# A change to a kernel

A Trainium2 kernel in raw Bass. Each change is traced through the code before it is run; then its result is given, and at the end why.

## The inputs

The reference program's inputs, by name, type and shape:

~~~text
x: float32 [4, 512, 256]
cond_1024: float32 [4, 256]
L0_cond_adaln_mamba_w: float32 [256, 768]
L0_cond_adaln_mamba_b: float32 [768]
L0_cond_adaln_mlp_w: float32 [256, 768]
L0_cond_adaln_mlp_b: float32 [768]
L0_cond_mlp_w1: float32 [256, 512]
L0_cond_mlp_w2: float32 [256, 512]
L0_cond_mlp_w3: float32 [512, 256]
L0_cond_fwd_in_w: float32 [256, 1024]
L0_cond_fwd_xproj_w: float32 [512, 640]
L0_cond_fwd_dt_bias: float32 [512]
L0_cond_fwd_A_log: float32 [512, 64]
L0_cond_fwd_D: float32 [512]
L0_cond_fwd_out_w: float32 [512, 256]
L0_cond_bwd_in_w: float32 [256, 1024]
L0_cond_bwd_xproj_w: float32 [512, 640]
L0_cond_bwd_dt_bias: float32 [512]
L0_cond_bwd_A_log: float32 [512, 64]
L0_cond_bwd_D: float32 [512]
L0_cond_bwd_out_w: float32 [512, 256]
L1_cond_mat_qkv_w: float32 [768, 256]
L1_cond_q_bias: float32 [256]
L1_cond_v_bias: float32 [256]
L1_cond_scale_mul: float32 [1, 16, 1, 1]
L1_cond_proj_w: float32 [256, 256]
L1_cond_proj_b: float32 [256]
L1_cond_ada_w: float32 [1536, 256]
L1_cond_ada_b: float32 [1536]
L1_cond_fc1_w: float32 [1024, 256]
L1_cond_fc1_b: float32 [1024]
L1_cond_fc2_w: float32 [256, 1024]
L1_cond_fc2_b: float32 [256]
~~~

## The kernel

This version passes the check below. Parts that the changes do not touch are left out, as marked.

~~~python
from contextlib import ExitStack
import concourse.bass as bass
from concourse import mybir
F32 = mybir.dt.float32
BF16 = mybir.dt.bfloat16
ALU = mybir.AluOpType
ACT = mybir.ActivationFunctionType
AX = mybir.AxisListType
P = 128
B = 4
L = 512
D = 256
DI = 512
NS = 64
HID = 512
FF = 1024
H = 16
HD = D // H
TT = L // P
KD = D // P
KI = DI // P
KH = HID // P
KF = FF // P
LANE = 32
HG = P // LANE
NG = H // HG
STEPS = TT * NG
UNITS = TT * H
LEAD = 31
LEAD_BANKS = 6
S_BANKS = 3
T_BANKS = HG
S_STEP = 3
PERIODS = UNITS // HG
S_PERIODS = (UNITS - LEAD) // S_STEP
Q_MAX_PERIOD = {HG * g - 2: g for g in range(1, NG)}
LANES_PERIOD = {HG * (g + 1) + 1: g for g in range(NG - 1)}
TURN_PERIODS = sorted(list(Q_MAX_PERIOD) + list(LANES_PERIOD)) + [PERIODS]
PAIR = 2
PAIRS = KI // PAIR
ROWS = 4
TURNS = NS // ROWS
HALF = ROWS // 2
SLOTS = 2
STATES = 3
DIAGS = 4
PRODUCT_AT = (3, 8, 13, 18, 24, 26, 28, 36, 41)
GROUP = 8
GROUPS = NS // GROUP
PITCH = P + 1
BATCH_ROWS = 2 * NS
TILE_CREDIT = SLOTS * KI
SUM_CREDIT = STATES * KI
WEIGH_CREDIT = HALF * PAIRS + 1
LN_BANK = 6
O_BANK = 4
O_LOW_BANK = 2
O_LOW_PERIOD = 12
Y_TURN_AT = (56, 57, 58, 59)
Y_COPY_AT = (57, 58, 59, 60)
PROJECT_AT = (60, 61, 62, 63)
V_BANK = 2
OUT_BANK = 4
FC1_BANKS = (4, 5, 0, 1, 2, 3, 6, 7)
FC1_TURN_AT = {0: 2, 2: 3}
KEEP = 2
MLP_BANKS = ((4, 5), (0, 1), (2, 3), (6, 7))
MLP_TURN_AT = {0: 2, 1: 3}
OUT_GATE_AT = (10, 22, 50, 58)
QK_BANK = 4
TURN_BANK = 6
LATE_TURN_AT = {1: 1, 4: 2, 7: 3}
INFLOW_BANKS = 2
GUEST_BANK = 2
SUM_LAG = 2 * KI + 2
DT_CAP = 30.0
IN_AT = (0, 1, 2, 4, 6, 8, 9, 10, 12, 13, 14, 15, 17, 18, 19, 20)
SKIP_AT = (3, 5, 7, 11)
TANH_AT = (4, 6, 10, 12, 15, 17, 20, 22)
TANH_REST_AT = (5, 7, 11, 13, 16, 18, 20, 23)
C_AT = (21, 22, 23, 24)
C_COPY_AT = 26
C_COPY_REST_AT = 27
DT_AT = ((26, 27, 28, 29), (32, 33, 34, 35), (36, 37, 38, 39), (40, 41, 42, 43))
DT_CAP_AT = (30, 36, 40, 44)
DT_CAP_REST_AT = (31, 37, 41, 45)
DT_EXP_AT = (32, 38, 42, 46)
DT_LOG_AT = (33, 39, 43, 47)
DT_READY_AT = (33, 39, 43, 47)
DT_READY_REST_AT = (34, 39, 43, 48)
DTX_AT = (34, 40, 44, 48)
B_TOK_AT = 30
B_COPY_AT = 31
DTX_TURN_AT = (49, 50, 52, 53)
DTX_COPY_AT = (51, 52, 54, 55)
AHEAD_STATS_AT = (2, 3, 8, 9)
AHEAD_AGGR_AT = 14
AHEAD_VAR_AT = 16
AHEAD_POWER_AT = 17
AHEAD_NORM_AT = (19, 23, 27, 31)
AHEAD_TURN_AT = (57, 58)
AHEAD_SHIFT_AT = (59, 60)
EPS_MAMBA = 1e-5
EPS_LN = 1e-6
EPS_NORM = 1e-12
MAX_SCALE_MUL = 4.605170185988092
SHIFT, SCALE = 0, 1
GATE_MAMBA, GATE_MLP, GAMMA1, GAMMA2 = range(4)
Q_BIAS, V_BIAS, PROJ_B, FC2_B = range(4)
INPUTS = {
# ... lines 111 to 132 left out
def build(nc, inp, out):
    ctx = ExitStack()
    with ctx:
        def sb(name, shape, dtype=F32):
            return ctx.enter_context(nc.sbuf_tensor(name, shape, dtype))
        def sem(name):
            return ctx.enter_context(nc.semaphore(name))
# ... lines 140 to 168 left out
        x_in = sb("x_in", [P, TT, D])
# ... lines 170 to 182 left out
        x_ssm, x_mlp = [part[:, 2 * i:2 * i + 2, :].rearrange("p r l -> p (r l)").rearrange("p (t d) -> p t d", d=D) for i in range(2)]
        x_att = x_ssm
        x_out = x_mlp
# ... lines 186 to 194 left out
        c_spill = nc.dram_tensor("c_spill", [2 * B, TURNS, 2, HALF * L], F32).ap()
        gate_spill = nc.dram_tensor("gate_spill", [B, 4 * D], F32).ap()
# ... lines 197 to 206 left out
        diag_ring = nc.dram_tensor("diag_ring", [2 * GROUP, P * PITCH], F32).ap()
# ... lines 208 to 228 left out
        o_t = state[:, 2:2 + KD, :]
# ... lines 230 to 232 left out
        banks = [ctx.enter_context(nc.psum_tensor(f"bank{i}", [P, 512], F32))[:] for i in range(8)]
# ... lines 234 to 274 left out
        ln_ready = sem("ln_ready")
# ... lines 276 to 352 left out
        neg_ready = sem("neg_ready")
        q_max_turned = sem("q_max_turned")
        q_max_ready = sem("q_max_ready")
        scores_t_mm = sem("scores_t_mm")
        probs_t_ready = sem("probs_t_ready")
        pv_mm = sem("pv_mm")
        lanes_ready = sem("lanes_ready")
        lanes_turned = sem("lanes_turned")
        sum_inv_ready = sem("sum_inv_ready")
        o_ready = sem("o_ready")
        o_turned = sem("o_turned")
        o_t_low = sem("o_t_low")
        o_t_high = sem("o_t_high")
        pads_zero = sem("pads_zero")
        fc1_mm = sem("fc1_mm")
        fc1_ready = sem("fc1_ready")
        SSM = ["dt_b", "a_log", "d_skip", "out_w"]
        REST = ["w3", "qkv_w", "row_b", "scale_mul", "proj_w", "fc1_b"]
        home = dict(cond=cond[:], mod_b=mod_b[:], gate_w=gate_w, dt_b=dt_b[:], a_log=a_log[:],
                    d_skip=d_skip[:], out_w=out_w[:], w3=w3[:], qkv_w=qkv_w[:], row_b=row_b[:], scale_mul=scale_mul[:],
                    proj_w=proj_w[:], fc1_b=fc1_b[:])
        ROW_INPUTS = ("row_b", "scale_mul")
        def load(eng, name, signal):
            src = inp[name].partition_broadcast(P) if name in ROW_INPUTS else inp[name]
            if name == "scale_mul":
                src = inp[name][0, :].partition_broadcast(P)
            eng.dma_start(home[name], src).then_inc(signal, 16)
        RES = 4
        x_of = [x_in, x_ssm, x_mlp, x_att, x_out]
        x_rows = inp["x"].rearrange("b (t p) d -> b p t d", p=P)
        out_rows = out.rearrange("b (t p) d -> b p t d", p=P)
        def lead_last(bank):
            return max(u for u in range(LEAD) if u % LEAD_BANKS == bank)
        def score_slot(u):
            n = u - LEAD
            return n + sum(p < n // S_STEP for p in TURN_PERIODS)
        def turn_slot(p):
            return min(p + 1, S_PERIODS) * S_STEP + TURN_PERIODS.index(p)
        def score_bank(u):
            return banks[u % LEAD_BANKS] if u < LEAD else banks[ring_bank(score_slot(u))]
        def ring_bank(slot):
            return (slot + 1) % S_BANKS
        def turn_bank(p):
            return banks[ring_bank(turn_slot(p))]
        def t_bank(v):
            return S_BANKS + (v + T_BANKS - 1) % T_BANKS
        def t_head(v):
            return (LEAD + v // HG * S_STEP + 2 + v % HG) % HG
        block = ctx.enter_context(nc.Block())
        @block.sync
        def _(sp):
# ... lines 404 to 406 left out
            def load_mod(i, signal):
                sp.dma_start(mod_w[:, :, i, :, :], inp["mod_w"][:, :, i, :, :]).then_inc(signal, 16)
            load(sp, "mod_b", mod_first_loaded)
            load_mod(0, mod_first_loaded)
            def load_in(d, kc):
                sp.dma_start(in_w[:, kc, :], inp["in_w"][d][:, kc, :]).then_inc(in_loaded, 16)
            def load_xproj(d, kc):
                sp.dma_start(xproj_w[:, kc, :], inp["xproj_w"][d][:, kc, :]).then_inc(xproj_loaded, 16)
            def load_fc1(kc):
                sp.dma_start(fc1_w[:, kc, :], inp["fc1_w"][:, kc, :]).then_inc(fc1_loaded, 16)
            def load_w12(w):
                sp.dma_start(w12[:, w, :, :], inp["w12"][:, w, :, :]).then_inc(w12_loaded, 16)
            def spill(n):
                sp.wait_ge(c_t_ready, n + 1)
                sp.dma_start(c_spill[n:n + 1].rearrange("a m h (j l) -> (a m h j) l", l=L), c_t).then_inc(c_spilled, 16)
            def load_gate_next(b):
                sp.dma_start(gate_next[:], gate_spill[b:b + 1, GATE_MAMBA * D:(GATE_MAMBA + 1) * D].rearrange("b d -> (b d)")
                             .partition_broadcast(P)).then_inc(gate_next_loaded, 16)
            def spread_rows(b, r):
                n, m, half = b * 2 + r // NS, r % NS // ROWS, r % ROWS // HALF
                sp.wait_ge(weighed, (b * BATCH_ROWS + r - HALF) * PAIRS + WEIGH_CREDIT)
                sp.dma_start(c_rows[:, half, :, :].rearrange("p j l -> p (j l)"),
                             c_spill[n:n + 1, m, half, :].partition_broadcast(P)).then_inc(c_loaded[half], 16)
            load_mod(1, mod_loaded)
            def scatter_diag(n, g):
                at = n * GROUPS + g
                sp.wait_ge(b_tok_ready, n + 1)
                if at > 1:
                    sp.wait_ge(diag_loaded[0], 16 * HALF * (at - 1))
                    sp.wait_ge(diag_loaded[1], 16 * HALF * (at - 1))
                slots = slice(at % 2 * GROUP, (at % 2 + 1) * GROUP)
                sp.dma_start(diag_cells[:, slots, 0], b_tok[:, n % 2, TT - 1, g * GROUP:(g + 1) * GROUP],
                             allow_slow_non_contiguous=True).then_inc(diag_scattered, 16)
            def load_diag(row):
                sp.wait_ge(diag_scattered, 16 * (row // GROUP + 1))
                if row >= DIAGS:
                    sp.wait_ge(inflow_turned, (row - HALF) * KI + TILE_CREDIT)
                slot, at = row % DIAGS, row % (2 * GROUP)
                sp.dma_start(b_diag[:, slot:slot + HALF, :], diag_squares[:, at:at + HALF, :]).then_inc(diag_loaded[slot // HALF], 16)
# ... lines 446 to 471 left out
            def batch(b, last):
                for r in range(0, BATCH_ROWS, HALF):
# ... lines 474 to 485 left out
                    if d == 0 and at == 2:
                        if b == 0:
                            sp.wait_ge(gate_spilled, 16)
                            load_gate_next(0)
                        sp.dma_start(x_in[:], x_rows[b]).then_inc(x_loaded, 16)
                    if d == 1 and at == 46:
                        sp.dma_start(gate[:].rearrange("p g d -> p (g d)"),
# ... lines 493 to 526 left out
                sp.wait_ge(out_ready, (b + 1) * TT)
                sp.dma_start(out_rows[b], x_out[:]).then_inc(out_stored, 16)
            for b in range(B):
                batch(b, b == B - 1)
# ... lines 531 to 544 left out
            def prepare(n, d, s):
                if s in DTX_AT:
                    k = DTX_AT.index(s)
                    pool.wait_ge(dt_ready, n * KI + k + 1)
                    pool.tensor_tensor(dtx[:, k, :], dt[:, d, k, :], xs[:, k, :], ALU.mult).then_inc(dtx_ready, 1)
            def look_ahead(b, s):
                if s == AHEAD_VAR_AT:
                    pool.wait_ge(ahead_aggr, (b + 1) * TT)
                    pool.tensor_scalar(var_eps[:], mean_var[:, :, 1], EPS_MAMBA, None, ALU.add).then_inc(ahead_var, 1)
                if s == AHEAD_POWER_AT:
                    pool.wait_ge(ahead_var, b + 1)
                    pool.tensor_tensor(rstd[:], var_eps[:], minus_half[:].to_broadcast([P, TT]), ALU.pow).then_inc(ahead_power, 1)
                if s in AHEAD_NORM_AT:
                    t = AHEAD_NORM_AT.index(s)
                    pool.wait_ge(ahead_power, b + 1)
                    pool.tensor_scalar(x_norm[:, t, :], x_ahead[:, t, :], mean_var[:, t, 0:1], rstd[:, t:t + 1],
                                       ALU.subtract, ALU.mult).then_inc(ahead_norm, 1)
            def gate_out(i):
                pool.wait_ge(gate_next_loaded, 16)
                part_w = out_w[:, i // 2, i % 2 * PAIR:(i % 2 + 1) * PAIR, :]
                pool.tensor_tensor(part_w, part_w, gate_next[:].unsqueeze(1).to_broadcast([P, PAIR, D]),
                                   ALU.mult).then_inc(out_w_gated, 1)
            def gate_next_out(b):
                pool.wait_ge(gate_next_loaded, (b + 1) * 16)
                pool.wait_ge(out_w_loaded, b * 16)
                all_w = out_w[:].rearrange("p a k d -> p (a k) d")
                pool.tensor_tensor(all_w, all_w, gate_next[:].unsqueeze(1).to_broadcast([P, 2 * KI, D]),
                                   ALU.mult).then_inc(out_w_gated, 1)
            def weigh(b, r):
                pool.wait_ge(c_loaded[r % ROWS // HALF], (b * 2 * TURNS + r // ROWS + 1) * 16)
                c_row = c_rows[:, r % ROWS // HALF, r % HALF, :].unsqueeze(1)
                state_row = state_slots[r % STATES]
                if r < BATCH_ROWS - 2:
                    pool.wait_ge(scanned, (b * BATCH_ROWS + r + 1) * KI + TILE_CREDIT)
                    pool.tensor_tensor(state_row, state_row, c_row.to_broadcast([P, KI, L]), ALU.mult).then_inc(weighed, PAIRS)
                    return
                for h in range(PAIRS if r < BATCH_ROWS - 1 else PAIRS - 1):
                    pair = state_row[:, h * PAIR:(h + 1) * PAIR, :]
                    pool.wait_ge(scanned, (b * BATCH_ROWS + r) * KI + (h + 1) * PAIR + TILE_CREDIT)
                    pool.tensor_tensor(pair, pair, c_row.to_broadcast([P, PAIR, L]), ALU.mult).then_inc(weighed, 1)
# ... lines 585 to 640 left out
        def _(act):
# ... lines 642 to 645 left out
            def ln(b, i):
                n = (b * 3 + i - 1) * TT
                if b == 0 and i == 1:
                    act.wait_ge(mod_ready, 4)
                def shift(t):
                    act.wait_ge(ln_turned, n + t + 1)
                    for f in range(KD):
                        act.activation(h_t[:, f, t * P:(t + 1) * P], banks[LN_BANK + t % 2][:, f * P:(f + 1) * P], ACT.Identity,
                                       bias=mod[:, i, SHIFT, f, b:b + 1], scale=mod[:, i, SCALE, f, b:b + 1]).then_inc(ln_ready, 1)
                def root(t):
                    act.wait_ge(ln_aggr, n + t + 1)
                    act.activation(std[:, t:t + 1], mean_var[:, t, 1:2], ACT.Sqrt, bias=eps_of).then_inc(ln_std, 1)
                def copy_rows(t):
                    if i == 3:
                        act.activation(x_att[:, t, :], banks[t][:, 0:D], ACT.Copy).then_inc(res_copied, 1)
                eps_of = eps[:, 0:1] if i == 1 else eps[:, 1:2]
                if i == 2:
                    for t in range(TT):
                        root(t)
                        if t:
                            shift(t - 1)
                    shift(TT - 1)
                    return
                root(0)
                root(1)
                shift(0)
                shift(1)
                root(2)
                copy_rows(0)
                root(3)
                copy_rows(1)
                for t in (2, 3):
                    shift(t)
                    copy_rows(t)
            def prepare(n, d, s):
# ... lines 681 to 698 left out
                if s == B_COPY_AT:
                    act.wait_ge(b_tok_mm, n + 1)
                    act.activation(b_tok[:, d, :, :], guest[0].rearrange("p (t c) -> p t c", c=P)[:, :, 0:NS],
                                   ACT.Copy).then_inc(b_tok_ready, 1)
                if s in DTX_COPY_AT:
                    k = DTX_COPY_AT.index(s)
                    act.wait_ge(dtx_turned, n * KI + k + 1)
                    act.activation(dtx_tok[:, d, :, k * P:(k + 1) * P], guest[k % 2].rearrange("p (t c) -> p t c", c=P),
                                   ACT.Copy).then_inc(dtx_tok_ready, 1)
            def look_ahead(b, s):
                if s == AHEAD_SHIFT_AT[1]:
                    act.wait_ge(ahead_turned, (b + 1) * KD)
                    act.wait_ge(mod_half, 1)
                    act.activation(h_ssm[:, 1, :], guest[0], ACT.Identity, bias=mod[:, 0, SHIFT, 1, b:b + 1],
                                   scale=mod[:, 0, SCALE, 1, b:b + 1]).then_inc(h_high_ready, 1)
            def feed_scan(b, r):
# ... lines 715 to 722 left out
                for t in range(TT - 1):
                    last_tok = act.activation(inflow_tok[:, r % SLOTS, t, :], dtx_tok[:, d, t, :], ACT.Copy,
                                              scale=b_tok[:, d, t, s:s + 1])
                if s in PRODUCT_AT:
                    last_tok = act.activation(last_block[:, r % SLOTS, :], dtx_tok[:, d, TT - 1, :], ACT.Copy,
                                              scale=b_tok[:, d, TT - 1, s:s + 1])
                last_tok.then_inc(inflow_tok_ready, 1)
# ... lines 730 to 745 left out
            def batch(b, last):
                for r in range(BATCH_ROWS):
# ... lines 748 to 756 left out
                    if d == 1 and s in Y_COPY_AT:
                        k = Y_COPY_AT.index(s)
                        act.wait_ge(y_low_turned, b * KI + k + 1)
                        act.activation(y_chan[0][:, k, :], guest[k % 2], ACT.Copy).then_inc(y_low_ready, 1)
                act.preload_act_table_set("sqrt_and_others")
                for t in range(TT):
                    act.wait_ge(y_turned, b * TT + t + 1)
                    act.activation(y_chan[1][:, :, t * P:(t + 1) * P], banks[KI + t].rearrange("p (k c) -> p k c", c=P),
                                   ACT.Copy).then_inc(y_high_ready, 1)
                ln(b, 1)
                for m in range(KH):
# ... lines 768 to 770 left out
                def root(t):
                    act.wait_ge(norm_sq_ready, b * TT + t + 1)
                    act.activation(norm[:, t, :], norm_sq[:, t, :], ACT.Sqrt).then_inc(norm_ready, 1)
                for t in range(TT):
                    act.wait_ge(q_ready, b * TT + t + 1)
                    act.activation(qk[:, t, D:2 * D], banks[QK_BANK + t % 2][:, D:2 * D], ACT.Copy)
                    act.activation(qk_sq[:, t, D:2 * D], banks[QK_BANK + t % 2][:, D:2 * D], ACT.Square).then_inc(k_ready, 1)
                    act.activation(qk_sq[:, t, 0:D], qk[:, t, 0:D], ACT.Square).then_inc(sq_ready, 1)
# ... lines 779 to 782 left out
                for i in range(2):
                    act.wait_ge(v_mm, b * TT + 2 * i + 2)
                    act.activation(v_ones[:, 2 * i:2 * i + 2, :, 0:HD],
                                   banks[V_BANK + i].rearrange("p (t h e) -> p t h e", t=2, e=HD), ACT.Copy).then_inc(v_ready, 1)
                for i in range(1, 2 * NG):
                    g = i // 2
                    act.wait_ge(qk_turned, b * 2 * NG + i + 1)
                    to = k_t[:, g, :] if i % 2 else q_t[:, g, :]
                    act.activation(to, banks[TURN_BANK + i % 2], ACT.Copy).then_inc(qk_t_ready, 1)
                def lanes(g):
                    act.wait_ge(pv_mm, (b * NG + g + 1) * TT)
                    act.activation(o_lanes[:, g, :], banks[7], ACT.Copy).then_inc(lanes_ready, 1)
                act.wait_ge(q_max_turned, b * NG + 1)
                act.activation(q_t[:, 0, :], banks[7], ACT.Copy).then_inc(q_max_ready, 1)
                for v in range(UNITS):
                    g, at = v // STEPS, v % STEPS
                    act.wait_ge(scores_t_mm, b * UNITS + v + 1)
                    if v >= len(probs_t):
                        act.wait_ge(pv_mm, b * NG * TT + (v - len(probs_t)) // HG + 1)
                    act.activation(probs_t[v % len(probs_t)], banks[t_bank(v)], ACT.Exp,
                                   scale=-1.0).then_inc(probs_t_ready, 1)
                    if g and at == HG - 1:
                        lanes(g - 1)
                lanes(NG - 1)
                act.preload_act_table_set("sqrt_and_others")
                act.wait_ge(o_turned, (b + 1) * 2)
                act.activation(o_t[:, 1, 0:L // 2], banks[O_BANK + 1][:, 0:L // 2], ACT.Copy).then_inc(o_t_high, 1)
                ln(b, 3)
                for m in range(KF):
                    act.wait_ge(fc1_mm, b * KF + m + 1)
                    act.activation(gelu_h[:, m, :], banks[FC1_BANKS[m]], ACT.Gelu, bias=fc1_b[:, m:m + 1]).then_inc(fc1_ready, 1)
                if not last:
                    act.preload_act_table_set("exp_and_others")
                    feed_scan(b + 1, 0)
                    feed_scan(b + 1, 1)
            for b in range(B):
                batch(b, b == B - 1)
        @block.tensor
        def _(pe):
# ... lines 822 to 826 left out
            def modulate(i):
                c = cond if i < 2 else silu_cond
                for w in range(2):
                    for f in range(KD):
                        at = (w * KD + f) * B
                        for kc in range(KD):
                            last = pe.matmul(banks[KI + i][:, at:at + B], mod_w[:, kc, i, w, f * P:(f + 1) * P], c[:, kc, :],
                                             start=(kc == 0), stop=(kc == KD - 1))
                last.then_inc(mod_mm, 1)
            def gates(h):
                c = silu_cond if h else cond
                for kc in range(KD):
                    last = pe.matmul(banks[KI + h][0:B, :], c[:, kc, :],
                                     gate_w[:, kc, 2 * h:2 * h + 2, :].rearrange("p g d -> p (g d)"),
                                     start=(kc == 0), stop=(kc == KD - 1))
                last.then_inc(gate_mm, 1)
            def ln_turn(b, i, t):
                n = (b * 3 + i - 1) * TT + t
                pe.wait_ge(ln_norm, n + 1)
                if t > 1:
                    pe.wait_ge(ln_ready, (n - 1) * KD)
                for f in range(KD):
                    last = pe.transpose(banks[LN_BANK + t % 2][:, f * P:(f + 1) * P], x_norm[:, t, f * P:(f + 1) * P], ident[:])
                last.then_inc(ln_turned, 1)
            def ln_wait(b, i, t):
                pe.wait_ge(ln_ready, ((b * 3 + i - 1) * TT + t + 1) * KD)
            def ln(b, i):
                for t in range(TT):
                    ln_turn(b, i, t)
                    for _ in range(KEEP):
                        pe.matmul(banks[O_BANK][:, 0:D], ident[:], qkv_w[:, 0, 0:D], start=True, stop=True)
                ln_wait(b, i, TT - 1)
            def halves(to, lhs, rhs, h, start, stop):
                out = None
                for half in h:
                    c = slice(half * L // 2, (half + 1) * L // 2)
                    out = pe.matmul(to[:, c], lhs, rhs[:, c], start=start and half == 0, stop=stop, skip_group_check=True)
                return out
            def prepare(n, d, s, h=(0, 1), first=False):
# ... lines 866 to 929 left out
            def look_ahead(b, s, n):
                if s in AHEAD_TURN_AT:
                    f = AHEAD_TURN_AT.index(s)
                    if f == 0:
                        pe.wait_ge(ahead_norm, (b + 1) * TT)
                        if n is not None:
                            pe.wait_ge(dtx_tok_ready, (n + 1) * KI)
                    for t in range(TT):
                        last = pe.transpose(guest[1 - f][:, t * P:(t + 1) * P], x_norm[:, t, f * P:(f + 1) * P], ident[:])
                    last.then_inc(ahead_turned, 1)
            def turn_inflow(b, r, k):
# ... lines 941 to 945 left out
                pe.wait_ge(scanned, row * KI + k - INFLOW_BANKS + 1 + TILE_CREDIT)
                to = banks[k % INFLOW_BANKS]
                if r % NS in PRODUCT_AT:
                    for t in range(TT):
                        tile = inflow_tok[:, r % SLOTS, t, :] if t < TT - 1 else last_block[:, r % SLOTS, :]
                        last = pe.transpose(to[:, t * P:(t + 1) * P], tile[:, k * P:(k + 1) * P], ident[:])
                    last.then_inc(inflow_turned, 1)
                    return
                for t in range(TT - 1):
                    pe.transpose(to[:, t * P:(t + 1) * P], inflow_tok[:, r % SLOTS, t, k * P:(k + 1) * P], ident[:])
                pe.matmul(to[:, (TT - 1) * P:TT * P], dtx_tok[:, d, TT - 1, k * P:(k + 1) * P],
                          b_diag[:, r % DIAGS, :], start=True, stop=True).then_inc(inflow_turned, 1)
            def sum_up(b, r, k):
# ... lines 959 to 974 left out
                last.then_inc(summed, 1)
            def skip_term(d, k, half):
                for t in (2 * half, 2 * half + 1):
                    last = pe.matmul(banks[KI + t][:, k * P:(k + 1) * P], xs[:, k, t * P:(t + 1) * P], d_diag[:, d, k, :],
                                     start=False, stop=True, skip_group_check=True)
                if half:
                    last.then_inc(skip_summed, 1)
            def scan_row(b, r, last):
# ... lines 983 to 1004 left out
            def turn_low(b, k):
                if k < 2:
                    pe.wait_ge(dtx_tok_ready, (b * 2 + (2 if b == B - 1 else 3)) * KI)
                else:
                    pe.wait_ge(y_low_ready, b * KI + k - 1)
                for t in range(TT):
                    last = pe.transpose(guest[k % 2][:, t * P:(t + 1) * P], y_tok[:, 0, t, k * P:(k + 1) * P], ident[:])
                last.then_inc(y_low_turned, 1)
            def project_low(b, t, k):
                if t == PAIR and k == 0:
                    pe.wait_ge(out_w_gated, len(OUT_GATE_AT) + b)
                pe.wait_ge(y_low_ready, b * KI + max(k, t) + 1)
                pe.matmul(banks[t][:, 0:D], y_chan[0][:, k, t * P:(t + 1) * P], out_w[:, 0, k, :], start=(k == 0), stop=False)
            def project(d, t, tiles=range(KI)):
                for k in tiles:
                    last = pe.matmul(banks[t][:, 0:D], y_chan[d][:, k, t * P:(t + 1) * P], out_w[:, d, k, :],
                                     start=(d == 0 and k == 0), stop=(d == 1 and k == KI - 1))
                if d == 1:
                    last.then_inc(res_mm, 1)
            def turn_high(b, t):
                pe.wait_ge(y_ready, (b * 2 + 1) * TT + t + 1)
                for k in range(KI):
                    last = pe.transpose(banks[KI + t][:, k * P:(k + 1) * P], y_tok[:, 1, t, k * P:(k + 1) * P], ident[:])
                last.then_inc(y_turned, 1)
            def add_rows(t):
                pe.matmul(banks[t][:, 0:D], ident[:], x_mlp[:, t, :], start=True, stop=False)
            def project_heads(t, f):
                last = pe.matmul(banks[t][:, 0:D], o_t[:, f, t * P:(t + 1) * P], proj_g[:, f, :], start=False, stop=(f == KD - 1))
                if f == KD - 1:
                    last.then_inc(res_mm, 1)
            def turn_o(f, to):
                for t in range(TT):
                    last = pe.transpose(to[:, t * P:(t + 1) * P], o_rows[:, t, f * P:(f + 1) * P], ident[:])
                last.then_inc(o_turned, 1)
            pe.wait_ge(mod_first_loaded, 32)
            modulate(0)
            pe.wait_ge(mod_loaded, 32)
            modulate(1)
            for at in range(NS):
                look_ahead(0, at, None)
            modulate(2)
            for at in range(NS):
                prepare(0, 0, at, first=True)
            pe.wait_ge(mod_last_loaded, 16)
# ... lines 1049 to 1053 left out
            def batch(b, last):
# ... lines 1055 to 1066 left out
                    sum_up(b, r, k)
                project(0, 0, range(PAIR, KI))
                for t in range(TT):
                    turn_high(b, t)
                    project(0, 1, (t,))
                for t in range(TT):
                    pe.wait_ge(y_high_ready, b * TT + t + 1)
                    project(1, t)
                    if t > 1:
                        ln_turn(b, 1, t - 2)
                def mlp_half(m, w, half):
                    for kc in range(KD):
                        out = halves(banks[MLP_BANKS[m][w]], w12[:, w, kc, m * P:(m + 1) * P], h_t[:, kc, :], (half,),
                                     kc == 0, kc == KD - 1)
                    return out
                pe.wait_ge(rest_loaded, 16 * len(REST))
                pe.wait_ge(w12_loaded, 32 * (b + 1))
                ln_wait(b, 1, 1)
                for m in range(KH):
                    if max(MLP_BANKS[m]) < TT:
                        pe.wait_ge(res_ready, b * 2 * TT + max(MLP_BANKS[m]) + 1)
                    if min(MLP_BANKS[m]) >= LN_BANK:
                        ln_wait(b, 1, TT - 1)
                    for w in range(2):
                        mlp_half(m, w, 0)
                    if m in MLP_TURN_AT:
                        ln_turn(b, 1, MLP_TURN_AT[m])
                for m in range(KH):
                    for w in range(2):
                        mlp_half(m, w, 1).then_inc(mlp_mm, 1)
# ... lines 1097 to 1108 left out
                for t in range(TT):
                    ln_wait(b, 2, t)
                    pe.wait_ge(res_ready, (b * 2 + 1) * TT + t + 1)
                    if t > 1:
# ... lines 1113 to 1120 left out
                def value_tile(t):
                    to = banks[V_BANK + t // 2][:, t % 2 * D:(t % 2 + 1) * D]
                    pe.matmul(to, ident[0:1, 0:1].to_broadcast([1, P]), row_b[0:1, V_BIAS, :], start=True, stop=False,
                              skip_group_check=True)
                    for kc in range(KD):
                        last = pe.matmul(to, h_t[:, kc, t * P:(t + 1) * P], qkv_w[:, kc, 2 * D:3 * D], start=False,
                                         stop=(kc == KD - 1), skip_group_check=True)
                    last.then_inc(v_mm, 1)
                for t in range(TT):
                    value_tile(t)
                def turn_heads(g):
                    for i in range(2):
                        if g:
                            pe.wait_ge(qk_t_ready, b * (2 * NG - 1) + 2 * (g - 1) + i)
                        for t in range(TT):
                            pe.wait_ge(qk_unit, b * TT + t + 1)
                            last = pe.transpose(banks[TURN_BANK + i][:, t * P:(t + 1) * P], qk_pad[:, t, i * NG + g, :], ident[:])
                        last.then_inc(qk_turned, 1)
# ... lines 1139 to 1155 left out
                def scores(u):
# ... lines 1157 to 1166 left out
                    pe.matmul(score_bank(u), q_t[a, g, t * P:(t + 1) * P], k_t[a, g, :], start=True,
                              stop=True).then_inc(scores_mm, 1)
                def turn_q_max(g, to):
                    pe.wait_ge(neg_ready, b * UNITS + (g + 1) * STEPS)
                    for t in range(TT):
                        last = pe.transpose(to[:, t * P:(t + 1) * P], qk_pad[:, t, g, :], ident[:])
                    last.then_inc(q_max_turned, 1)
                def scores_t(v):
# ... lines 1175 to 1186 left out
                def weigh(j):
                    g, kt = j // TT, j % TT
                    pe.wait_ge(probs_t_ready, b * UNITS + (j + 1) * HG)
                    if g and kt == 0:
                        pe.wait_ge(lanes_ready, b * NG + g)
                    for v in range(j * HG, (j + 1) * HG):
                        i = t_head(v)
                        last = pe.matmul(banks[7][i * LANE:(i + 1) * LANE, :], v_ones[:, kt, g * HG + i, :],
                                         probs_t[v % len(probs_t)], start=(kt == 0),
                                         stop=(kt == TT - 1), tile_position=(0, i * LANE))
                    last.then_inc(pv_mm, 1)
                def turn_lanes(g, to):
                    pe.wait_ge(lanes_ready, b * NG + g + 1)
                    for t in range(TT):
                        last = pe.transpose(to[:, t * P:(t + 1) * P], o_lanes[:, g, t * P:(t + 1) * P], ident[:])
                    last.then_inc(lanes_turned, 1)
                for u in range(LEAD):
# ... lines 1204 to 1209 left out
                for j in range(PERIODS):
# ... lines 1211 to 1224 left out
                        scores(u + 2)
                    if j:
                        weigh(j - 1)
                    if j in TURN_PERIODS:
                        slot_free(turn_slot(j))
                        if j in Q_MAX_PERIOD:
                            turn_q_max(Q_MAX_PERIOD[j], turn_bank(j))
                        else:
                            turn_lanes(LANES_PERIOD[j], turn_bank(j))
                    if j == O_LOW_PERIOD:
                        pe.wait_ge(q_max_ready, (b + 1) * NG)
                        pe.wait_ge(o_ready, b * NG + 2)
                        turn_o(0, banks[O_LOW_BANK])
                    if j == PERIODS - 2:
                        pe.wait_ge(mlp_biased, b + 1)
                        pe.wait_ge(o_ready, b * NG + 2)
                        pe.wait_ge(o_t_low, b + 1)
                        add_rows(1)
                        add_rows(2)
                    if j == PERIODS - 1:
                        pe.wait_ge(o_ready, b * NG + 3)
                        add_rows(0)
                        pe.wait_ge(probs_t_ready, b * UNITS + UNITS - 2)
                        add_rows(3)
                weigh(PERIODS - 1)
                pe.wait_ge(proj_gated, b + 1)
                for t in range(TT):
                    project_heads(t, 0)
                turn_lanes(NG - 1, banks[7])
                pe.wait_ge(o_ready, (b + 1) * NG)
                turn_o(1, banks[O_BANK + 1])
                pe.wait_ge(o_t_high, b * 2 + 1)
                project_heads(0, 1)
                project_heads(1, 1)
                pe.wait_ge(o_t_high, (b + 1) * 2)
                project_heads(2, 1)
                project_heads(3, 1)
                def fc1_half(m, half):
                    for kc in range(KD):
                        last = halves(banks[FC1_BANKS[m]], fc1_w[:, kc, m * P:(m + 1) * P], h_t[:, kc, :], (half,),
                                      kc == 0, kc == KD - 1)
                    return last
                for t in range(2):
                    ln_turn(b, 3, t)
                    for _ in range(KEEP):
                        pe.matmul(banks[O_BANK][:, 0:D], ident[:], qkv_w[:, 0, 0:D], start=True, stop=True)
                pe.wait_ge(fc1_loaded, 16 * KD * (b + 1))
                ln_wait(b, 3, 1)
                for m in range(KF):
                    if FC1_BANKS[m] < TT:
                        pe.wait_ge(res_copied, b * TT + FC1_BANKS[m] + 1)
                    if FC1_BANKS[m] >= LN_BANK:
                        ln_wait(b, 3, TT - 1)
                    fc1_half(m, 0)
                    if m in FC1_TURN_AT:
                        ln_turn(b, 3, FC1_TURN_AT[m])
                for m in range(KF):
                    fc1_half(m, 1).then_inc(fc1_mm, 1)
                pe.wait_ge(fc2_gated, b + 1)
                for t in range(TT):
# ... lines 1285 to 1293 left out
        def _(dve):
# ... lines 1295 to 1310 left out
            def gates(h):
                if h == 0:
                    dve.wait_ge(gates_loaded, 32)
                dve.wait_ge(gate_mm, h + 1)
                dve.tensor_tensor(gate_all[:, 2 * h:2 * h + 2, :].rearrange("b g d -> b (g d)"), banks[KI + h][0:B, :],
                                  gate_b[:, 2 * h:2 * h + 2, :].rearrange("b g d -> b (g d)"), ALU.add).then_inc(gate_ready, 1)
            def spread(b, i, t):
                n = (b * 3 + i) * TT + t
                dve.wait_ge(ln_stat, n + 1)
                dve.bn_aggr(mean_var[:, t, :], stats[:, t, :]).then_inc(ln_aggr, 1)
            def normalise(b, i, t, x):
                n = (b * 3 + i) * TT + t
                dve.wait_ge(ln_std, n + 1)
                dve.reciprocal(rstd[:, t:t + 1], std[:, t:t + 1]).then_inc(ln_rstd, 1)
                dve.wait_ge(ln_rstd, n + 1)
                dve.scalar_tensor_tensor(x_norm[:, t, :], x, mean_var[:, t, 0:1], rstd[:, t:t + 1].to_broadcast([P, D]),
                                         ALU.subtract, ALU.mult).then_inc(ln_norm, 1)
            def residual_ln(b, i):
                x, to = x_of[i], x_of[i + 1]
                for t in range(TT):
                    n = (b * 2 + i) * TT + t
                    dve.wait_ge(res_mm, (b * RES + i) * TT + t + 1)
                    dve.tensor_tensor(to[:, t, :], banks[t][:, 0:D], x[:, t, :], ALU.add).then_inc(res_ready, 1)
                    if t:
                        spread(b, i, t - 1)
                    dve.wait_ge(res_ready, n + 1)
                    dve.bn_stats(stats[:, t, :], to[:, t, :]).then_inc(ln_stat, 1)
                    if t:
                        normalise(b, i, t - 1, to[:, t - 1, :])
                spread(b, i, TT - 1)
                normalise(b, i, TT - 1, to[:, TT - 1, :])
            def summed_ln(b, i):
                for t in range(TT):
                    dve.wait_ge(res_mm, (b * RES + i) * TT + t + 1)
                    dve.bn_stats(stats[:, t, :], banks[t][:, 0:D]).then_inc(ln_stat, 1)
                    if t:
                        normalise(b, i, t - 1, banks[t - 1][:, 0:D])
                    spread(b, i, t)
                normalise(b, i, TT - 1, banks[TT - 1][:, 0:D])
            def part_of(s, at, rest):
                if at == rest:
                    return slice(0, L)
                return slice(0, L // 2) if s == at else slice(L // 2, L)
            def prepare(n, d, s):
                for m in range(2 * KI):
# ... lines 1356 to 1358 left out
                    if s == TANH_AT[m]:
                        dve.wait_ge(tanh_ready, n * 2 * KI + m + 1)
                    to = xs[:, m, c] if m < KI else silu_z[:, d, m - KI, c]
                    last = dve.scalar_tensor_tensor(to, part[:, m % KI, c], 1.0, guest[m % 2][:, c], ALU.add, ALU.mult)
                    if s == TANH_REST_AT[m]:
# ... lines 1364 to 1388 left out
            def look_ahead(b, s):
# ... lines 1390 to 1398 left out
                if s == AHEAD_SHIFT_AT[0]:
                    dve.wait_ge(ahead_turned, b * KD + 1)
                    dve.wait_ge(mod_half, 1)
                    dve.tensor_scalar(h_ssm[:, 0, :], guest[1], mod[:, 0, SCALE, 0, b:b + 1],
                                      mod[:, 0, SHIFT, 0, b:b + 1], ALU.mult, ALU.add).then_inc(h_low_ready, 1)
            def scan_row(b, r, tiles):
                row = b * BATCH_ROWS + r
                time = slice(None, None, -1) if r // NS else slice(None)
                for k in tiles:
                    dve.wait_ge(decay_ready, row * KI + k + 1)
                    dve.wait_ge(inflow_turned, row * KI + k + 1 + TILE_CREDIT)
                    dve.wait_ge(summed, (row - STATES) * KI + k + 1 + SUM_CREDIT)
                    slot = r % SLOTS * KI + k
                    dve.tensor_tensor_scan(state_slots[r % STATES][:, k, time], decay[:, slot, time],
                                           banks[k % INFLOW_BANKS][:, time], 0.0, ALU.mult, ALU.add).then_inc(scanned, 1)
            def gate_rows(b, d):
                dve.wait_ge(summed, (b * 2 + d + 1) * NS * KI + SUM_CREDIT)
                for t in range(TT):
                    dve.tensor_tensor(y_tok[:, d, t, :], banks[KI + t], silu_z[:, d, t, :], ALU.mult).then_inc(y_ready, 1)
# ... lines 1418 to 1436 left out
            def batch(b, last):
# ... lines 1438 to 1466 left out
                def sum_squares(t):
                    dve.wait_ge(sq_ready, b * TT + t + 1)
                    dve.tensor_reduce(norm_sq[:, t, :], qk_sq[:, t, :].rearrange("p (h e) -> p h e", e=HD), AX.X,
                                      ALU.add).then_inc(norm_sq_ready, 1)
                def unit(t):
                    dve.wait_ge(norm_ready, b * TT + t + 1)
                    dve.tensor_scalar(norm_max[:, t, :], norm[:, t, :], EPS_NORM, None, ALU.max).then_inc(norm_max_ready, 1)
                    dve.wait_ge(norm_max_ready, b * TT + t + 1)
                    dve.reciprocal(norm_inv[:, t, :], norm_max[:, t, :]).then_inc(norm_inv_ready, 1)
                    dve.wait_ge(norm_inv_ready, b * TT + t + 1)
                    dve.tensor_tensor(norm_inv[:, t, :], norm_inv[:, t, :], qk_scale[:], ALU.mult).then_inc(qk_inv_ready, 1)
                    dve.wait_ge(qk_inv_ready, b * TT + t + 1)
                    pad = qk_pad[:, t, :, :].rearrange("p g (h e) -> p (g h) e", e=LANE)
                    dve.tensor_tensor(pad[:, :, 0:HD], qk[:, t, :].rearrange("p (h e) -> p h e", e=HD),
                                      norm_inv[:, t, :].unsqueeze(2).to_broadcast([P, 2 * H, HD]),
                                      ALU.mult).then_inc(qk_unit, 1)
# ... lines 1483 to 1499 left out
                def least(u):
                    t, g, i = u % STEPS // HG, u // STEPS, u % HG
                    dve.wait_ge(scores_mm, b * UNITS + u + 1)
                    lane = i * LANE + HD
                    dve.tensor_reduce(qk_pad[:, t, g, lane:lane + 1], score_bank(u), AX.X,
                                      ALU.min).then_inc(neg_ready, 1)
                def divide(g, at):
                    o = at.rearrange("p (t i e) -> p t i e", t=TT, e=LANE)
                    dve.wait_ge(lanes_turned, b * NG + g + 1)
                    dve.reciprocal(sum_inv[:, g % 2, :, :], o[:, :, :, HD]).then_inc(sum_inv_ready, 1)
                    dve.wait_ge(sum_inv_ready, b * NG + g + 1)
                    dve.tensor_tensor(o_rows[:, :, g * HG * HD:(g + 1) * HG * HD].rearrange("p t (i e) -> p t i e", e=HD),
                                      o[:, :, :, 0:HD], sum_inv[:, g % 2, :, :].unsqueeze(3).to_broadcast([P, TT, HG, HD]),
                                      ALU.mult).then_inc(o_ready, 1)
                for u in range(LEAD):
                    least(u)
                for j in range(PERIODS):
                    if j < S_PERIODS:
                        for m in range(S_STEP):
                            least(LEAD + j * S_STEP + m)
                    if j in Q_MAX_PERIOD:
                        g = Q_MAX_PERIOD[j]
                        dve.wait_ge(q_max_turned, b * NG + g + 1)
                        dve.tensor_copy(q_t[:, g, :], turn_bank(j)).then_inc(q_max_ready, 1)
                    if j in LANES_PERIOD:
                        divide(LANES_PERIOD[j], turn_bank(j))
                    if j == O_LOW_PERIOD:
                        dve.wait_ge(o_turned, b * 2 + 1)
                        dve.tensor_copy(o_t[:, 0, :], banks[O_LOW_BANK]).then_inc(o_t_low, 1)
                divide(NG - 1, banks[7])
                dve.wait_ge(o_turned, (b + 1) * 2)
                dve.wait_ge(o_t_high, b * 2 + 1)
                dve.tensor_copy(o_t[:, 1, L // 2:L], banks[O_BANK + 1][:, L // 2:L]).then_inc(o_t_high, 1)
                summed_ln(b, 2)
                dve.wait_ge(att_biased, b + 1)
                for t in range(TT):
                    dve.wait_ge(res_mm, (b * RES + 3) * TT + t + 1)
                    dve.tensor_tensor(x_out[:, t, :], banks[OUT_BANK + t][:, 0:D], x_att[:, t, :], ALU.add).then_inc(out_ready, 1)
            for b in range(B):
                batch(b, b == B - 1)
def kernel(**inputs):
    import numpy as np
    import concourse.bacc as bacc
    from concourse.bass_utils import run_bass_kernel_spmd
    a = {k: np.asarray(v) for k, v in inputs.items()}
    def cut(w):
        return w.reshape(-1, P, *w.shape[1:]).swapaxes(0, 1)
    mamba_w, mlp_w, ada_w = a["L0_cond_adaln_mamba_w"], a["L0_cond_adaln_mlp_w"], a["L1_cond_ada_w"].T
    mamba_b, mlp_b, ada_b = a["L0_cond_adaln_mamba_b"], a["L0_cond_adaln_mlp_b"], a["L1_cond_ada_b"]
    def col(w, i):
        return w[..., i * D:(i + 1) * D]
# ... lines 1551 to 1556 left out
    def both(name):
        return np.stack([cut(a[f"L0_cond_{d}_{name}"]) for d in ("fwd", "bwd")], 1)
# ... lines 1559 to 1583 left out
    for name, shape in INPUTS.items():
        arrays[f"in_{name}"] = np.ascontiguousarray(laid[name]).reshape(shape)
        aps[name] = nc.dram_tensor(f"in_{name}", shape, F32, kind="ExternalInput").ap()
    out = nc.dram_tensor("out", [B, L, D], F32, kind="ExternalOutput").ap()
# ... lines 1588 to 1591 left out
~~~

## The check

Each version is built for the chip and then run in the instruction-level simulator with its race detector on. The run must end, and the outputs must be finite and agree with the reference within bounds. A version can fail by a data race, a semaphore race, a deadlock, NaN or inf, wrong values, a read of memory that it has not written, or a refusal by the build. The simulator fills memory that was never written with NaN and refuses most reads of bytes that still belong to an earlier tile.

## Change 1, to the kernel above

~~~diff
--- before.py
+++ after.py
@@ -362,7 +362,8 @@
         o_ready = sem("o_ready")
         o_turned = sem("o_turned")
         o_t_low = sem("o_t_low")
-        o_t_high = sem("o_t_high")
+        o_t_first = sem("o_t_first")
+        o_t_last = sem("o_t_last")
         pads_zero = sem("pads_zero")
         fc1_mm = sem("fc1_mm")
         fc1_ready = sem("fc1_ready")
@@ -378,7 +379,7 @@
                 src = inp[name][0, :].partition_broadcast(P)
             eng.dma_start(home[name], src).then_inc(signal, 16)
         RES = 4
-        x_of = [x_in, x_ssm, x_mlp, x_att, x_out]
+        x_of = [x_in, x_ssm, x_mlp]
         x_rows = inp["x"].rearrange("b (t p) d -> b p t d", p=P)
         out_rows = out.rearrange("b (t p) d -> b p t d", p=P)
         def lead_last(bank):
@@ -806,7 +807,7 @@
                 lanes(NG - 1)
                 act.preload_act_table_set("sqrt_and_others")
                 act.wait_ge(o_turned, (b + 1) * 2)
-                act.activation(o_t[:, 1, 0:L // 2], banks[O_BANK + 1][:, 0:L // 2], ACT.Copy).then_inc(o_t_high, 1)
+                act.activation(o_t[:, 1, 0:L // 2], banks[O_BANK + 1][:, 0:L // 2], ACT.Copy).then_inc(o_t_first, 1)
                 ln(b, 3)
                 for m in range(KF):
                     act.wait_ge(fc1_mm, b * KF + m + 1)
@@ -848,6 +849,8 @@
                 for f in range(KD):
                     last = pe.transpose(banks[LN_BANK + t % 2][:, f * P:(f + 1) * P], x_norm[:, t, f * P:(f + 1) * P], ident[:])
                 last.then_inc(ln_turned, 1)
+            def ln_wait_first(b, i, t):
+                pe.wait_ge(ln_ready, ((b * 3 + i - 1) * TT + t) * KD + 1)
             def ln_wait(b, i, t):
                 pe.wait_ge(ln_ready, ((b * 3 + i - 1) * TT + t + 1) * KD)
             def ln(b, i):
@@ -1076,12 +1079,14 @@
                         ln_turn(b, 1, t - 2)
                 def mlp_half(m, w, half):
                     for kc in range(KD):
+                        if kc and (m, w, half) == (0, 0, 0):
+                            ln_wait(b, 1, 1)
                         out = halves(banks[MLP_BANKS[m][w]], w12[:, w, kc, m * P:(m + 1) * P], h_t[:, kc, :], (half,),
                                      kc == 0, kc == KD - 1)
                     return out
                 pe.wait_ge(rest_loaded, 16 * len(REST))
                 pe.wait_ge(w12_loaded, 32 * (b + 1))
-                ln_wait(b, 1, 1)
+                ln_wait_first(b, 1, 1)
                 for m in range(KH):
                     if max(MLP_BANKS[m]) < TT:
                         pe.wait_ge(res_ready, b * 2 * TT + max(MLP_BANKS[m]) + 1)
@@ -1253,14 +1258,16 @@
                 turn_lanes(NG - 1, banks[7])
                 pe.wait_ge(o_ready, (b + 1) * NG)
                 turn_o(1, banks[O_BANK + 1])
-                pe.wait_ge(o_t_high, b * 2 + 1)
+                pe.wait_ge(o_t_first, b + 1)
                 project_heads(0, 1)
                 project_heads(1, 1)
-                pe.wait_ge(o_t_high, (b + 1) * 2)
+                pe.wait_ge(o_t_last, b + 1)
                 project_heads(2, 1)
                 project_heads(3, 1)
                 def fc1_half(m, half):
                     for kc in range(KD):
+                        if kc and (m, half) == (0, 0):
+                            ln_wait(b, 3, 1)
                         last = halves(banks[FC1_BANKS[m]], fc1_w[:, kc, m * P:(m + 1) * P], h_t[:, kc, :], (half,),
                                       kc == 0, kc == KD - 1)
                     return last
@@ -1269,7 +1276,7 @@
                     for _ in range(KEEP):
                         pe.matmul(banks[O_BANK][:, 0:D], ident[:], qkv_w[:, 0, 0:D], start=True, stop=True)
                 pe.wait_ge(fc1_loaded, 16 * KD * (b + 1))
-                ln_wait(b, 3, 1)
+                ln_wait_first(b, 3, 1)
                 for m in range(KF):
                     if FC1_BANKS[m] < TT:
                         pe.wait_ge(res_copied, b * TT + FC1_BANKS[m] + 1)
@@ -1528,8 +1535,7 @@
                         dve.tensor_copy(o_t[:, 0, :], banks[O_LOW_BANK]).then_inc(o_t_low, 1)
                 divide(NG - 1, banks[7])
                 dve.wait_ge(o_turned, (b + 1) * 2)
-                dve.wait_ge(o_t_high, b * 2 + 1)
-                dve.tensor_copy(o_t[:, 1, L // 2:L], banks[O_BANK + 1][:, L // 2:L]).then_inc(o_t_high, 1)
+                dve.tensor_copy(o_t[:, 1, L // 2:L], banks[O_BANK + 1][:, L // 2:L]).then_inc(o_t_last, 1)
                 summed_ln(b, 2)
                 dve.wait_ge(att_biased, b + 1)
                 for t in range(TT):
~~~

### Trace

1. The diff, hunk by hunk.
- Hunk 1: semaphore `o_t_high` is replaced by `o_t_first` and `o_t_last`.
- Hunk 2: `x_of` loses `x_att` and `x_out`; indices 0 to 2 remain.
- Hunk 3: the ScalarE copy of `banks[O_BANK + 1][:, 0:256]` (bank 5) into `o_t[:, 1, 0:256]` now increments `o_t_first`.
- Hunk 4: new `ln_wait_first`, a TensorE wait on `ln_ready`.
- Hunk 5: `mlp_half` gains `ln_wait(b, 1, 1)` before `kc = 1` of the first group; the wait before the loop becomes `ln_wait_first(b, 1, 1)`. Touches `h_t`, bank 4.
- Hunk 6: TensorE waits on `o_t_first` and `o_t_last` at `b + 1`; `fc1_half` gains `ln_wait(b, 3, 1)` before `kc = 1` of the first group.
- Hunk 7: the wait before the fc1 loop becomes `ln_wait_first(b, 3, 1)`. Touches `h_t`, banks 4 and 5.
- Hunk 8: VectorE drops `dve.wait_ge(o_t_high, b * 2 + 1)`; its copy of bank 5, columns 256:512, increments `o_t_last`.

2. Semaphore count: one more name in total. The Trainium skill, in "Trainium Kernel Development and Optimization", gives 256 semaphores per NeuronCore. The declarations lie in lines 234 to 368, partly left out, so the total cannot be formed; the growth is one.

3. `x_of`: is index 3 or 4 still read? The printed reader is `x, to = x_of[i], x_of[i + 1]` in `residual_ln`. `res_ready` counts `(b * 2 + i) * TT`, two calls a batch, so i is 0 or 1 and the highest index is 2. The third norm is `summed_ln(b, 2)`, which reads banks only, and the final add names `x_out` and `x_att` directly. The calls themselves are in the left-out part of the VectorE `batch`.

4. `ln_wait_first` for the MLP. `shift(t)` increments `ln_ready` once per `f`, with KD = 2, and writes `h_t[:, f, t * 128:(t + 1) * 128]`. For b = 0, i = 1 the increments are: 1 = (t0, f0), 2 = (t0, f1), 3 = (t1, f0), 4 = (t1, f1). `ln_wait_first(0, 1, 1)` waits for (0 + 1) * 2 + 1 = 3. The first matmul, kc = 0, half 0, reads `h_t[:, 0, 0:256]`, written by increments 1 and 3. Could 3 be reached by other increments? Only ScalarE's `shift` increments it in the printed lines, each increment is attached to its activation, and the Trainium skill's page "PSUM — Partial Sum Buffer" states that ScalarE's queue is strict FIFO and that an attached update fires on completion. So 3 covers both writes.

5. The second matmul, kc = 1, reads `h_t[:, 1, 0:256]`, written by increments 2 and 4. It is preceded by `ln_wait(0, 1, 1)`, which needs (0 + 1 + 1) * 2 = 4. For b = 1 the base is 3 * 4 * 2 = 24, giving 27 and 28. For b = 3 the base is 72, giving 75 and 76. Every later `mlp_half` stands behind this wait in TensorE's stream. `MLP_BANKS[0]` is (4, 5), and the first call is (0, 0, 0), so the condition is met exactly once, on the right call.

6. Does the earlier matmul collide in PSUM with `shift(1)`, f = 1, still running? The matmul writes bank 4; the activation reads `banks[LN_BANK + 1]`, bank 7. Bank 4 was last read by the ScalarE `y_chan[1]` copy, which TensorE awaited through `y_high_ready` at `b * TT + t + 1`. The banks differ, and the earlier reader is complete.

7. The fc1 case, i = 3. For b = 0 the base is 2 * 4 * 2 = 16: `ln_wait_first` needs 19, the inner `ln_wait` needs 20. For b = 3 the base is 11 * 8 = 88: 91 and 92. ScalarE runs `root(0)`, `root(1)`, `shift(0)`, `shift(1)`, so the counts match step 4. `FC1_BANKS[0]` is 4, written just before by the `KEEP` matmuls on the same engine. Can the inner wait block for ever? `shift(1)` needs only `ln_turned` for t = 1, issued before the loop. No cycle forms.

8. The split counters on TensorE. ScalarE increments `o_t_first` once a batch, VectorE increments `o_t_last` once a batch; each has a single producer. `project_heads(0, 1)` and `(1, 1)` read `o_t[:, 1, 0:256]` behind `o_t_first >= b + 1`. `(2, 1)` and `(3, 1)` read columns 256:512 behind `o_t_last >= b + 1`. For b = 0 the value is 1, for b = 3 it is 4. The next TensorE write to bank 5, `fc1_half(1, 0)`, stands behind both waits. The data flow into the projection is ordered.

9. The removed wait. Before the change VectorE waited for `o_t_high >= b * 2 + 1`, the increment of the ScalarE copy, before reading bank 5. Now the two streams read:
- ScalarE: `act.wait_ge(o_turned, (b + 1) * 2)`, then the copy from `banks[O_BANK + 1][:, 0:L // 2]`.
- VectorE: `dve.wait_ge(o_turned, (b + 1) * 2)`, then the copy from `banks[O_BANK + 1][:, L // 2:L]`.

For b = 0 both are released when `turn_o(1, banks[5])` brings `o_turned` to 2. Both operands span 128 partitions, so all four quadrants of one 2 KiB bank: bytes 0 to 1023 for ScalarE, 1024 to 2047 for VectorE.

10. Does another line order the two reads? VectorE's earlier waits in `divide(3, banks[7])` are `lanes_turned` and `sum_inv_ready`. `lanes_turned` follows `lanes_ready`, from `lanes(NG - 1)`, which precedes the ScalarE copy. The ScalarE copy itself precedes `o_turned`'s release in no chain: it waits on it. In the other direction, ScalarE's first later wait tied to VectorE is `ln_aggr` in `root(0)`, after its copy. Neither copy is ordered before the other.

11. Are two reads of disjoint columns a conflict? The Trainium skill's page "PSUM — Partial Sum Buffer" states that two engines on one bank and quadrant at once raise `PSUM_COLLISION`, a ScalarE read with a VectorE read included, whether or not the columns are the same, and that guarding goes by bank and quadrant rather than address. The removed wait was that guard. The pair is unordered in every batch, first at b = 0.

12. The SBUF side of the same pair: the writes go to `o_t[:, 1, 0:256]` and `o_t[:, 1, 256:512]`, disjoint bytes, each with its own reader behind its own wait.

13. Weighing. The finer `ln_ready` waits cover what their matmuls read (steps 4 to 7), the new counters are consistent (step 8), and `x_of` stays in range on the printed lines. The one fault found is the unordered ScalarE and VectorE access to bank 5, absent an ordering edge on every schedule. The forecast is a data race, a PSUM bank conflict on `banks[O_BANK + 1]`, met at the end of attention in batch 0.

Verdict before the run: it fails with a data race (chance of passing: 10 in 100).

### Result

The version failed with a data race.

~~~text
PsumBankConflict: PSUM bank conflict (core 0): Activation READ(bank5) and the earlier DVE READ(bank5) both use PSUM bank 5, partitions 0-31, and nothing orders them: the earlier instruction is DVE instruction #792 and engine Activation is only synchronized with DVE instructions through #791.
Prior Instruction I-38993 : DVE TensorCopy wait:S[o_turned]>=2 out=[dt.float32@states_set+1792:[[4096, 128], [1, 256]]] in=[dt.float32@bank5_set+256:[[512, 128], [1, 256]]]  update:S[o_t_last]++1
Current Instruction I-5584 : ACT Activation wait:S[o_turned]>=2 out=[dt.float32@states_set+1536:[[4096, 128], [1, 256]]] in=[dt.float32@bank5_set:[[512, 128], [1, 256]], 0, 1, 0] func=ActivationFunctionType.Copy  update:S[o_t_first]++1
~~~

## Trying a fix

Steps 9 to 11 found this: the message's bank 5 readers are I-5584, Activation, and I-38993, DVE #792, both released by `o_turned` at 2. Activation knows DVE only through #791. VectorE needs its dropped guard back, as a wait on `o_t_first`.

~~~diff
--- before.py
+++ after.py
@@ -1536,4 +1536,5 @@
                 divide(NG - 1, banks[7])
                 dve.wait_ge(o_turned, (b + 1) * 2)
+                dve.wait_ge(o_t_first, b + 1)
                 dve.tensor_copy(o_t[:, 1, L // 2:L], banks[O_BANK + 1][:, L // 2:L]).then_inc(o_t_last, 1)
                 summed_ln(b, 2)
~~~

The ScalarE copy increments `o_t_first` once a batch on completion, so `b + 1` (1 to 4) puts the VectorE read of bank 5 after it. ScalarE's copy waits only on `o_turned`, which needs nothing from the VectorE copy, so no cycle forms. The split counters and the finer `ln_ready` waits remain. A small risk is that the first message hid a fault at those waits, though their counts, 3 and 4 or 19 and 20, held. Chance of passing: 94 in 100.

The patched version passed the check.

The run confirms that a VectorE wait on `o_t_first` at `b + 1` orders the bank 5 reads in all four batches; the patched version was not run on a chip. It cures the fault and adds no more order than the shared bank needs. It gives up the overlap of the two copies, which the change sought by dropping the wait. The split counters and finer `ln_ready` waits stay and passed with it, though no run tested them alone.

## Why change 1 failed

The deciding rule stands in the page cited in step 11: two engines on one bank and quadrant must be ordered, reads included, even on disjoint columns. The same two reads stand in the passing kernel, where `dve.wait_ge(o_t_high, b * 2 + 1)` held VectorE until the ScalarE copy completed.

By that page a chip would be harmed where the reads overlap: `PSUM_COLLISION`, status 1004, mostly wrong data read (not run on a chip).

The trace in hindsight. Steps 9 to 11 decided it: the removed wait, the search for another ordering line, and the bank-and-quadrant rule. Step 2 left the semaphore total unformed and step 3 left the `residual_ln` calls to left-out lines. The patched version keeps the added semaphore, the shortened `x_of` and the `ln_wait_first` waits, and it passed. That settles steps 2 and 3 for this check, and no second fault showed behind the first.

To carry over. When a wait between two engines is removed so that they evacuate PSUM in parallel, check whether both operands lie in one bank and quadrant. Disjoint columns and read-only access do not remove the need for an ordering wait, separate banks or separate quadrants.
